# A change to a kernel

A Trainium2 kernel in Tile for eight cores. Each change is traced through the code before it is run; then its result is given, and at the end why.

## The kernel

This version passes the check below. Parts that the changes do not touch are left out, as marked.

~~~python
# ... lines 1 to 3 stand in the diff
from concourse import mybir
F32 = mybir.dt.float32
BF = mybir.dt.bfloat16
I32 = mybir.dt.int32
ALU = mybir.AluOpType
ACT = mybir.ActivationFunctionType
AX = mybir.AxisListType
ALL8 = ("core_a", "core_b", "hbm")
MAGIC = 12582912.0
NT = 6
CH = 96
T = 72
TP = 80
def input_shard_spec():
# ... lines 18 to 47 stand in the diff
        ev2 = sb.tile([1, 8], F32, name="ev2")
        ev3 = sb.tile([1, 8], F32, name="ev3")
        ev4 = sb.tile([1, 8], F32, name="ev4")
        ev5 = sb.tile([1, 8], F32, name="ev5")
        ev6 = sb.tile([96, 8, 16], F32, name="ev6")
        x2all = sb.tile([128, 5, 192], BF, name="x2all")
        wpall = sb.tile([128, 8, 82], BF, name="wpall")
# ... lines 55 to 95 stand in the diff
        pid = Q.partition_id()
        Q.dma_start(out=jcol[:], in_=jt_d[bass.ds(pid, 1)].rearrange("o p j -> (o p) j"))
# ... lines 98 to 186 stand in the diff
            xT = sb.tile([96, 2, T], F32, name="xT")
            V.tensor_copy(out=xT[:], in_=tp[:])
# ... lines 189 to 252 stand in the diff
            S.activation(out=tq[:, 1], in_=qv[:, 1], func=ACT.Identity, scale=f1[0:96, 1:2], bias=mag[0:96, :])
# ... lines 254 to 279 stand in the diff
                    P.matmul(vt[:, c * 2 + i, :], lhsT=vpad[:, c, i, :], rhs=idb[0:96, 0:96], start=True, stop=True)
            S.copy(out=VM[0:36, :, 0:336].rearrange("p b (i s) -> p b i s", s=112)[:, :, :, 0:16],
                   in_=vt[0:36, :, 0:48].rearrange("p b (i d) -> p b i d", d=16))
# ... lines 283 to 363 stand in the diff
            V.tensor_tensor(out=r[:], in0=r[:], in1=xq[:], op=ALU.add)
            st6 = sb.tile([96, 16], F32, name="st6")
            for c in range(2):
                V.bn_stats(out=st6[:, 6 * c:6 * c + 6], in_=r[:, c, :])
            V.tensor_reduce(out=st6[:, 12:14], in_=r[:], op=ALU.max, axis=AX.X)
            V.tensor_reduce(out=st6[:, 14:16], in_=r[:], op=ALU.min, axis=AX.X)
            w = xchg(5, ev6[:], st6[:], repeat="R p f -> S p R f")
            w()
# ... lines 372 to 381 stand in the diff
            V.tensor_reduce(out=gn[:], in_=ev6[:, :, 14:16].rearrange("p r f -> p f r"), op=ALU.min, axis=AX.X)
# ... lines 383 to 409 stand in the diff
            for k in range(2):
                P.transpose(tp[:, k, :], x2[:, 96 * k:96 * k + 96], idf[0:T, 0:T])
            x2T = sb.tile([96, 2, T], F32, name="x2T")
            V.tensor_copy(out=x2T[:], in_=tp[:])
            x2Tb = sb.tile([96, 2, T], BF, name="x2Tb")
            S.copy(out=x2Tb[:], in_=tp[:])
            lp = ptile([T, 128], F32, "mm", 3)
            for k in range(2):
                P.matmul(lp[:], lhsT=x2T[:, k, :], rhs=wgT[:, k, :], start=(k == 0), stop=(k == 1))
            sig = sb.tile([T, 128], F32, name="sig")
            S.activation(out=sig[:], in_=lp[:], func=ACT.Sigmoid)
            S.activation(out=dum[0:1, 1:2], in_=sig[0:1, 0:1], func=ACT.Silu)
            V.tensor_tensor(out=chs[:, 0:128], in0=sig[:], in1=ebias[:], op=ALU.add)
            mx8 = sb.tile([T, 8], F32, name="mx8")
            V.max(out=mx8[:], in_=chs[:])
            rep = sb.tile([T, 130], F32, name="rep")
            V.match_replace(out=rep[:], in_to_replace=mx8[:], in_values=chs[:], imm_value=-3.0e38)
            msk = sb.tile([T, 128], BF, name="msk")
            V.tensor_tensor(out=msk[:], in0=rep[:, 0:128], in1=chs[:, 0:128], op=ALU.not_equal)
            tpm = ptile([128, T], BF)
            P.transpose(tpm[:], msk[:], idb[0:T, 0:T])
            big = sb.tile([128, T], F32, name="big")
            S.activation(out=big[:], in_=tpm[:], func=ACT.Identity, scale=1100.0, bias=n1024[:])
            cs = sb.tile([128, T], F32, name="cs")
            V.tensor_tensor_scan(out=cs[:], data0=oneT[:], data1=tpm[:], initial=0.0, op0=ALU.mult, op1=ALU.add)
            G.tensor_copy(out=wp_[:, 80:81], in_=cs[:, T - 1:T])
            V.tensor_tensor(out=wp_[:, 0:T], in0=cs[:], in1=big[:], op=ALU.min)
            wpo = xchg(7, wpall[:], wp_[:], repeat="R p f -> S p R f")
            wsel = sb.tile([T, 128], F32, name="wsel")
            wsum = sb.tile([T, 1], F32, name="wsum")
            V.scalar_tensor_tensor(out=wsel[:], in0=sig[:], scalar=1.0, in1=msk[:], op0=ALU.mult, op1=ALU.mult, accum_out=wsum[:])
            V.tensor_scalar(out=wsum[:], in0=wsum[:], scalar1=1e-20, scalar2=None, op0=ALU.add)
            V.reciprocal(out=wsum[:], in_=wsum[:])
            wselb = sb.tile([T, 128], BF, name="wselb")
            V.tensor_scalar(out=wselb[:], in0=wsel[:], scalar1=wsum[:], scalar2=2.5, op0=ALU.mult, op1=ALU.mult)
            tpw = ptile([128, T], BF)
            P.transpose(tpw[:], wselb[:], idb[0:T, 0:T])
            S.copy(out=ww_[:, 0:T], in_=tpw[:])
            www = xchg(8, wwall[:], ww_[:], repeat="R p f -> S p R f")
        with tc.psum_pool(name="psB", bufs=1) as ps:
            def ptile(shape, dt, tag, bufs=1):
                return ps.tile(shape, dt, tag=tag, bufs=bufs, name=tag)
            acc = [ptile([128, 512], F32, f"acc{i}") for i in range(2)]
            sint = sb.tile([116, 8, T], BF, name="sint")
            for hf in range(2):
                gp = ptile([116, 4, CH], F32, "g")
                up = ptile([116, 4, CH], F32, "u")
                for w_, dst in ((wsg, gp), (wsu, up)):
                    for m in range(4):
                        st = (2 * hf + m // 2) * 232 + m % 2
                        for k in range(2):
                            P.matmul(dst[:, m, 0:T], lhsT=w_[:, k, st:st + 231:2], rhs=x2Tb[:, k, :], start=(k == 0), stop=(k == 1))
                sg = sb.tile([116, 4, CH], BF, name=f"ssg{hf}")
                S.activation(out=sg[:, :, 0:T], in_=gp[:, :, 0:T], func=ACT.Silu)
                V.tensor_tensor(out=sint[:, hf * 4:hf * 4 + 4, :], in0=up[:, :, 0:T], in1=sg[:, :, 0:T], op=ALU.mult)
            yp = ptile([T, 200], F32, "y", 2)
            for m in range(8):
                P.matmul(yp[:, 0:192], lhsT=sint[:, m, :], rhs=wsd[:, m // 2, 192 * (m % 2):192 * (m % 2) + 192], start=(m == 0), stop=(m == 7))
            hsh = sb.tile([T, 192], F32, name="hsh")
            wpo()
            cnt = wpall[:, :, 80]
            tot = sb.tile([128, 1], F32, name="tot")
            V.tensor_reduce(out=tot[:], in_=cnt, op=ALU.add, axis=AX.X)
            ab = sb.tile([128, 2], BF, name="ab")
            V.tensor_tensor(out=ab[:], in0=tot[:].to_broadcast([128, 2]), in1=thr2[:], op=ALU.is_gt)
            ip = ptile([128, 2], F32, "y", 2)
            P.matmul(ip[:], lhsT=tri, rhs=ab[:], start=True, stop=False, skip_group_check=True)
            P.matmul(ip[:, 1:2], lhsT=oneb, rhs=ab[:, 0:1], start=False, stop=True, skip_group_check=True)
            idx = sb.tile([128, 2], F32, name="idx")
            V.tensor_tensor(out=idx[:], in0=ip[:], in1=ab[:], op=ALU.mult)
            sel = sb.tile([128, 2, NT], BF, name="sel")
            V.tensor_tensor(out=sel[:], in0=jcol[:].unsqueeze(1).to_broadcast([128, 2, NT]), in1=idx[:].unsqueeze(2).to_broadcast([128, 2, NT]), op=ALU.is_equal)
            ep = ptile([1, NT], F32, "y", 2)
            P.matmul(ep[:], lhsT=iotae, rhs=sel[:, 0, :], start=True, stop=False)
            P.matmul(ep[:], lhsT=iotae, rhs=sel[:, 1, :], start=False, stop=True)
# ... lines 485 to 487 left out
            for j in range(NT):
                a = sb.tile([96, 2, 928], BF, name=f"wgu{j}")
                b = sb.tile([116, 2, 384], BF, name=f"wdn{j}")
                e = Q.value_load(ei[0:1, j:j + 1], min_val=0, max_val=127)
                Q.dma_start(out=a[:], in_=wgu_d[bass.ds(e, 1)].rearrange("o (k p) f -> p (o k) f", k=2))
                Q.dma_start(out=b[:], in_=wd_d[bass.ds(e, 1)].rearrange("o (a p b) f -> p (o a) (b f)", a=2, b=2))
# ... lines 494 to 496 left out
            V.tensor_tensor(out=s2[:, 0, :], in0=sel[:, 0, :], in1=sel[:, 1, :], op=ALU.add)
            V.tensor_scalar(out=s2[:, 1, :], in0=sel[:, 1, :], scalar1=-96.0, scalar2=None, op0=ALU.mult)
            inc = sb.tile([128, 8], F32, name="inc")
            V.tensor_tensor_scan(out=inc[:], data0=oneT[:, 0:8], data1=cnt, initial=0.0, op0=ALU.mult, op1=ALU.add)
            off = sb.tile([128, 8], BF, name="off")
            V.tensor_tensor(out=off[:], in0=inc[:], in1=cnt, op=ALU.subtract)
            wmr = sb.tile([128, 2, 5, 8, 16], BF, name="wmr")
            S.copy(out=wmr[:, 0], in_=wpall[:, :, 0:80].rearrange("p r (t q) -> p t r q", q=16))
            www()
            G.tensor_copy(out=wmr[:, 1], in_=wwall[:].rearrange("p r (t q) -> p t r q", q=16))
            op_ = ptile([8, NT], F32, "y", 2)
            P.matmul(op_[:], lhsT=off[:], rhs=s2[:, 0, :], start=True, stop=False)
            P.matmul(op_[:], lhsT=oneb[:, 0:8], rhs=s2[:, 1, :], start=False, stop=True)
            offs = sb.tile([8, NT], BF, name="offs")
            V.tensor_copy(out=offs[:], in_=op_[:])
            pcp = ptile([128, 5, NT], F32, "y", 2)
            pc = sb.tile([128, 2, 5, NT], BF, name="pc")
            for t in range(5):
                P.matmul(pcp[:, t, :], lhsT=wmr[:, 0, t].rearrange("p r q -> p (r q)"), rhs=s2[:, 0, :], start=True, stop=False)
                P.matmul(pcp[:, t, :], lhsT=rind, rhs=offs[:], start=False, stop=True)
            V.tensor_copy(out=pc[:, 0], in_=pcp[:])
            pcw = ptile([128, 5, NT], F32, "y", 2)
# ... lines 519 to 521 left out
            V.tensor_tensor(out=hsh[:], in0=yp[:, 0:192], in1=h1[:], op=ALU.add)
            wx2()
            st_ = {}
            def mk_O(j):
                O = sb.tile([128, 5, CH], BF, name=f"O{j}")
                V.tensor_tensor(out=O[:], in0=slot.unsqueeze(1).to_broadcast([128, 5, CH]),
                                in1=pc[:, 0, :, j:j + 1].to_broadcast([128, 5, CH]), op=ALU.is_equal)
                st_[j] = {"O": O}
            def gather(j):
                O = st_[j]["O"]
                xg = ptile([96, 200], F32, "xg")
                for k in range(2):
                    for t in range(5):
                        P.matmul(xg[:, 96 * k:96 * k + 96], lhsT=x2all[:, t, 96 * k:96 * k + 96], rhs=O[:, t, :], start=(t == 0), stop=(t == 4))
# ... lines 536 to 542 left out
            def transp(j):
                O = st_[j]["O"]
                otp = ptile([CH, 5, 128], BF, "ot")
                for t in range(5):
                    P.transpose(otp[:, t, :], O[:, t, :], idb)
                OT = sb.tile([CH, 5, 128], BF, name=f"OT{j}")
                S.copy(out=OT[:], in_=otp[:])
                st_[j]["OT"] = OT
            def gateup(j):
                xgs = st_[j]["xgs"]
                gp = ptile([116, 4, CH], F32, "g")
                up = ptile([116, 4, CH], F32, "u")
                for gi, dst in ((0, gp), (1, up)):
                    for m in range(4):
                        st = gi * 464 + (m // 2) * 232 + m % 2
                        for k in range(2):
                            P.matmul(dst[:, m, :], lhsT=wgu[j][:, k, st:st + 231:2], rhs=xgs[:, k, :], start=(k == 0), stop=(k == 1))
# ... lines 560 to 562 left out
                V.tensor_tensor(out=it[:], in0=up[:], in1=sg[:], op=ALU.mult)
                st_[j]["it"] = it
            def down(j):
                it = st_[j]["it"]
                yp = ptile([CH, 200], F32, "y", 2)
                for m in range(4):
                    P.matmul(yp[:, 0:192], lhsT=it[:, m, :], rhs=wdn[j][:, m // 2, 192 * (m % 2):192 * (m % 2) + 192], start=(m == 0), stop=(m == 3))
                ys = sb.tile([CH, 192], BF, name=f"ys{j}")
                S.activation(out=ys[:], in_=yp[:, 0:192], func=ACT.Copy, scale=st_[j]["wsl"][:])
# ... lines 572 to 596 left out
            S.copy(out=part[:, 2:4, :].rearrange("p a b -> p (a b)"), in_=acc[1][:, 0:384])
            V.tensor_copy(out=part[:, 4, 0:128], in_=acc[0][:, 384:512])
            V.tensor_copy(out=part[:, 4, 128:192], in_=acc[1][:, 384:448])
            w = xchg(9, rcv[:], part[:], rearrange="R (S q) t c -> S (t q) R c", sizes={"q": 16})
            w()
            fp = ptile([TP, 192], F32, "xg")
            for r_ in range(8):
                P.matmul(fp[:], lhsT=idb[0:TP, 0:TP], rhs=rcv[:, r_, :], start=(r_ == 0), stop=(r_ == 7))
# ... lines 605 to 608 left out
        Q.dma_start(out=outs[0].rearrange("(r b) t f -> (b t) r f", b=2), in_=fin[:])
~~~

## The check

Each version is built for the chip and then run in the instruction-level simulator with its race detector on. The run must end, and the outputs must be finite and agree with the reference within bounds. A version can fail by a data race, a semaphore race, a deadlock, NaN or inf, wrong values, a read of memory that it has not written, or a refusal by the build. The simulator fills memory that was never written with NaN and refuses most reads of bytes that still belong to an earlier tile. Tile gives a tile its slot at its first write; tiles of one tag take their slots in the order in which the code first writes them, while other ready work may be reordered; a deadlock over slots is found when the kernel is built. The race detector takes semaphore waits and drains, with what follows from them, as order. Queue order serves between TensorE's matmuls and transposes, except in the row-tile case below; on another engine it does not order a compute instruction's write after an earlier compute instruction's read, whatever the distance. It also counts as data races, when nothing orders them, two engines on one PSUM bank and 32-partition quadrant, reads included; two matmuls from different row tiles of one tiling mode into one bank and quadrant; and two Pool instructions in which different Q7 cores both read or both write the same 16 partitions, the cores being counted from each operand's start partition. A wait on an engine's compute instruction covers its earlier compute instructions. Most reads of SBUF or PSUM bytes last written under another tensor's name are refused, padding included.

## Change 1, to the kernel above

~~~diff
--- before.py
+++ after.py
@@ -1,3 +1,4 @@
+import contextlib
 import numpy as np
 import ml_dtypes
 import concourse.bass as bass
@@ -18,30 +19,33 @@
     return {"x": (ALL8, None, None, None)}
 def _consts():
     bf = ml_dtypes.bfloat16
-    cf = np.zeros((128, 136), np.float32)
-    cf[:, 0:128] = np.eye(128)
+    ca = np.eye(128, dtype=np.float32)
+    cb = np.zeros((128, 560), np.float32)
+    cb[:, 0:128] = np.triu(np.ones((128, 128)), 0)
+    cb[:, 128:256] = 1.0
+    for r in range(8):
+        cb[r, 256 + 16 * r:256 + 16 * r + 16] = 1.0
+    cb[:, 384:480] = np.arange(1, 97)[None, :]
+    cb[:, 480] = np.arange(128)
     for h in range(6):
-        cf[16 * h:16 * h + 16, 128 + h] = 1.0
-    cb = np.zeros((128, 128 * 4 + 96 + 2), np.float32)
-    cb[:, 0:128] = np.eye(128)
-    cb[:, 128:256] = np.triu(np.ones((128, 128)), 0)
-    cb[:, 256:384] = 1.0
-    for r in range(8):
-        cb[r, 384 + 16 * r:384 + 16 * r + 16] = 1.0
-    cb[:, 512:608] = np.arange(1, 97)[None, :]
-    cb[:, 608] = np.arange(128)
+        cb[16 * h:16 * h + 16, 481 + h] = 1.0
+    for img in range(2):
+        for a in range(6):
+            for b in range(6):
+                row = ((a // 3) * 2 + b // 3) * 9 + (a % 3) * 3 + b % 3
+                cb[row, 488 + img * 36 + a * 6 + b] = 1.0
+    cb[36, 488:560] = 1.0
     jt = np.zeros((8, 128, NT), np.float32)
     for p in range(8):
         jt[p] = (p + 1 + 8 * np.arange(NT))[None, :]
-    return cf, cb.astype(bf), jt
+    return ca.astype(bf), cb.astype(bf), jt
 def kernel(tc, ins, outs):
     nc = tc.nc
-    cf_np, cb_np, jt_np = _consts()
-    cf_d = nc.inline_tensor(cf_np, name="cst_f")
+    ca_np, cb_np, jt_np = _consts()
+    ca_d = nc.inline_tensor(ca_np, name="cst_a")
     cb_d = nc.inline_tensor(cb_np, name="cst_b")
     jt_d = nc.inline_tensor(jt_np, name="cst_j")
     V, S, P, G, Q = nc.vector, nc.scalar, nc.tensor, nc.gpsimd, nc.sync
-    import contextlib
     with contextlib.ExitStack() as es:
         sb = es.enter_context(tc.sbuf_pool(name="sb", bufs=1))
         ev1 = sb.tile([1, 8, 4], F32, name="ev1")
@@ -55,41 +59,42 @@
         wwall = sb.tile([128, 8, 80], BF, name="wwall")
         rcv = sb.tile([TP, 8, 192], BF, name="rcv")
         fin = sb.tile([T, 8, 192], BF, name="fin")
-        cc = es.enter_context(tc.collective(
-            replica_groups=[list(range(8))],
-            shared_outs=[ev1[:], ev2[:], ev3[:], ev4[:], ev5[:], ev6[:], x2all[:], wpall[:], wwall[:], rcv[:], fin[:]], sems=11))
-        sems = list(cc.sems)
-        def xchg(k, out, in_, **kw):
-            inc = cc.remote_dma_broadcast_einops(out, in_, remote_sem=sems[k], **kw)
-            return lambda: cc.wait_inc(sems[k], inc, acquire=[out])
         x = ins["x"]
-        xs = sb.tile([96, 12, 96], BF, name="xs")
-        for b in range(2):
-            for c in range(3):
-                src = x[b, c].rearrange("(f k) w -> k f w", k=16)
-                for a in range(2):
-                    (Q if a == 0 else S).dma_start(out=xs[32 * c + a:32 * c + 32:2, 6 * b:6 * b + 6, 0:88], in_=src[:, :, 8 * a:8 * a + 88])
+        ptab = ins["L0_tok_pos_table"]
+        wgu_d, wd_d = ins["L0_ffn_W_gate_up"], ins["L0_ffn_W_down"]
+        xs = sb.tile([48, 12, 96], BF, name="xs")
+        def load_x(eng, b, c):
+            eng.dma_start(out=xs[16 * c:16 * c + 16, 6 * b:6 * b + 6, :], in_=x[b, c].rearrange("(f k) w -> k f w", k=16))
+        pos = sb.tile([37, 192], BF, name="pos")
+        def load_pos(eng, k, k2):
+            st = k * 512 + k2 * 16
+            src = ptab[st:st + 480, :].rearrange("(l r) c -> l r c", r=160)[:, 0:11:5, :]
+            eng.dma_start(out=pos[(2 * k + k2) * 9:(2 * k + k2) * 9 + 9, :], in_=src)
+        wz = sb.tile([128, 512], BF, name="wz")
+        V.memset(wz[:], 0.0)
         cw = sb.tile([96, 2, 768], BF, name="cw")
+        ca = sb.tile([128, 128], BF, name="ca")
+        cb = sb.tile([128, 560], BF, name="cb")
+        win = sb.tile([96, 6, 192], BF, name="win")
+        wout = sb.tile([96, 2, 192], BF, name="wout")
         Q.dma_start(out=cw[:], in_=ins["L0_tok_conv_w"].rearrange("(t p) c k q -> p t (c k q)", p=96))
-        cb = sb.tile([128, 610], BF, name="cb")
+        S.dma_start(out=ca[:], in_=ca_d[:, :])
+        load_x(G, 0, 0)
+        Q.dma_start(out=win[:], in_=ins["L0_attn_w_in"].rearrange("(p t) c -> p t c", t=6))
+        load_x(S, 0, 1)
+        load_x(G, 0, 2)
+        load_x(S, 1, 0)
+        load_x(G, 1, 1)
+        load_x(S, 1, 2)
+        Q.dma_start(out=wout[:], in_=ins["L0_attn_w_out"].rearrange("(p t) c -> p t c", t=2))
         S.dma_start(out=cb[:], in_=cb_d[:, :])
-        cf = sb.tile([128, 136], F32, name="cf")
-        S.dma_start(out=cf[:], in_=cf_d[:, :])
-        win = sb.tile([96, 6, 192], BF, name="win")
-        Q.dma_start(out=win[:], in_=ins["L0_attn_w_in"].rearrange("(t p) c -> p t c", p=96))
-        wout = sb.tile([96, 2, 192], BF, name="wout")
-        S.dma_start(out=wout[:], in_=ins["L0_attn_w_out"].rearrange("(t p) c -> p t c", p=96))
-        pos = sb.tile([36, 192], BF, name="pos")
-        ptab = ins["L0_tok_pos_table"]
-        ids = [0, 5, 10, 16, 21, 26]
-        for a in range(6):
-            for c in range(2):
-                st = ids[a] * 32 + c * 16
-                (Q if a % 2 else S).dma_start(out=pos[a * 6 + c * 3:a * 6 + c * 3 + 3], in_=ptab[st:st + 11:5, :])
-        cbias = sb.tile([1, 192], BF, name="cbias")
-        Q.dma_start(out=cbias[:], in_=ins["L0_tok_conv_b"].rearrange("(o c) -> o c", o=1))
+        load_pos(Q, 0, 0)
+        load_pos(Q, 0, 1)
+        load_pos(G, 1, 0)
+        load_pos(S, 1, 1)
+        Q.dma_start(out=pos[36:37, :], in_=ins["L0_tok_conv_b"].rearrange("(o c) -> o c", o=1))
         wg = sb.tile([128, 192], BF, name="wg")
-        S.dma_start(out=wg[:], in_=ins["L0_ffn_Wg"][:, :])
+        Q.dma_start(out=wg[:], in_=ins["L0_ffn_Wg"][:, :])
         ebias = sb.tile([T, 128], BF, name="ebias")
         Q.dma_start(out=ebias[:], in_=ins["L0_ffn_e_bias"].rearrange("(o c) -> o c", o=1).broadcast_to([T, 128]))
         jcol = sb.tile([128, NT], F32, name="jcol")
@@ -98,89 +103,117 @@
         wsg = sb.tile([96, 2, 928], BF, name="wsg")
         Q.dma_start(out=wsg[:], in_=ins["L0_ffn_Wsg"].rearrange("(k p) f -> p k f", k=2))
         wsu = sb.tile([96, 2, 928], BF, name="wsu")
-        S.dma_start(out=wsu[:], in_=ins["L0_ffn_Wsu"].rearrange("(k p) f -> p k f", k=2))
+        Q.dma_start(out=wsu[:], in_=ins["L0_ffn_Wsu"].rearrange("(k p) f -> p k f", k=2))
         wsd = sb.tile([116, 4, 384], BF, name="wsd")
         Q.dma_start(out=wsd[:], in_=ins["L0_ffn_Wsd"].rearrange("(a p b) f -> p a (b f)", a=4, b=2))
-        idb = cb[:, 0:128]
-        tri = cb[:, 128:256]
-        oneb = cb[:, 256:384]
-        rind = cb[0:8, 384:512]
-        slot = cb[:, 512:608]
-        iotae = cb[:, 608:609]
-        idf = cf[:, 0:128]
-        hm = cf[:, 128:134]
+        cc = es.enter_context(tc.collective(
+            replica_groups=[list(range(8))],
+            shared_outs=[ev1[:], ev2[:], ev3[:], ev4[:], ev5[:], ev6[:], x2all[:], wpall[:], wwall[:], rcv[:], fin[:]], sems=11))
+        sems = list(cc.sems)
+        def xchg(k, out, in_, **kw):
+            inc = cc.remote_dma_broadcast_einops(out, in_, remote_sem=sems[k], **kw)
+            return lambda: cc.wait_inc(sems[k], inc, acquire=[out])
+        idb = ca[:]
+        tri = cb[:, 0:128]
+        oneb = cb[:, 128:256]
+        rind = cb[0:8, 256:384]
+        slot = cb[:, 384:480]
+        iotae = cb[:, 480:481]
+        pos2 = cb[0:37, 488:560]
         onef = sb.tile([1, 128], F32, name="onef")
-        V.memset(onef[:], 1.0)
+        V.memset(onef[:], 1.0 / 127.0)
+        o127 = sb.tile([1, 128], F32, name="o127")
+        V.memset(o127[:], 127.0)
+        on2 = sb.tile([2, 128], F32, name="on2")
+        V.memset(on2[:], 1.0)
         mag = sb.tile([128, 1], F32, name="mag")
         V.memset(mag[:], MAGIC)
-        mhalf = sb.tile([128, 2], F32, name="mhalf")
-        G.memset(mhalf[:], -0.5)
+        n1024 = sb.tile([128, 1], F32, name="n1024")
+        V.memset(n1024[:], -1024.0)
+        thr2 = sb.tile([128, 2], F32, name="thr2")
+        V.memset(thr2[:, 0:1], 0.5)
+        V.memset(thr2[:, 1:2], 96.5)
+        dum = sb.tile([1, 4], F32, name="dum")
+        V.memset(dum[:], 0.0)
         vpad = sb.tile([96, 2, 2, 128], BF, name="vpad")
-        G.memset(vpad[:], 0.0)
+        V.memset(vpad[:], 0.0)
+        apad = sb.tile([108, 4, 2, 64], BF, name="apad")
+        V.memset(apad[:], 0.0)
         VM = sb.tile([128, 4, 384], BF, name="VM")
-        G.memset(VM[:], 0.0)
-        apad = sb.tile([108, 4, 2, 64], BF, name="apad")
-        G.memset(apad[:], 0.0)
+        V.memset(VM[:], 0.0)
+        st1 = sb.tile([128, 4], F32, name="st1")
+        V.memset(st1[:], 1e-8)
+        st3 = sb.tile([128, 1], F32, name="st3")
+        V.memset(st3[:], 3.0e38)
         x2b = sb.tile([TP, 192], BF, name="x2b")
-        G.memset(x2b[:], 0.0)
+        V.memset(x2b[:], 0.0)
         wp_ = sb.tile([128, 82], BF, name="wp_")
-        G.memset(wp_[:], -1024.0)
+        V.memset(wp_[:], -1024.0)
         ww_ = sb.tile([128, 80], BF, name="ww_")
-        G.memset(ww_[:], 0.0)
+        V.memset(ww_[:], 0.0)
         oneT = sb.tile([128, T], F32, name="oneT")
-        G.memset(oneT[:], 1.0)
+        V.memset(oneT[:], 1.0)
         chs = sb.tile([T, 130], F32, name="chs")
-        G.memset(chs[:], 3.0e38)
-        n1024 = sb.tile([128, 1], F32, name="n1024")
-        G.memset(n1024[:], -1024.0)
-        thr2 = sb.tile([128, 2], F32, name="thr2")
-        G.memset(thr2[:, 0:1], 0.5)
-        G.memset(thr2[:, 1:2], 96.5)
-        dum = sb.tile([1, 2], F32, name="dum")
-        wgu_d, wd_d = ins["L0_ffn_W_gate_up"], ins["L0_ffn_W_down"]
+        V.memset(chs[:], 3.0e38)
+        idft = sb.tile([128, 128], F32, name="idft")
+        G.tensor_copy(out=idft[:], in_=ca[:])
+        idf = idft[:]
+        hmt = sb.tile([96, 6], F32, name="hmt")
+        G.tensor_copy(out=hmt[:], in_=cb[0:96, 481:487])
+        S.activation(out=dum[0:1, 2:3], in_=dum[0:1, 3:4], func=ACT.Exp)
         with tc.psum_pool(name="psA", bufs=1) as ps:
             def ptile(shape, dt=F32, tag="tp", bufs=3):
                 return ps.tile(shape, dt, tag=tag, bufs=bufs, name=tag)
-            def bcast_row(row, n, name):
-                o = ptile([128, n], F32, "st", 2)
-                P.matmul(o[:], lhsT=onef[:], rhs=row, start=True, stop=True)
-                return o
-            def colmax(st, p, n, name):
-                tp = ptile([n, p], F32, "st", 2)
-                P.transpose(tp[:], st, idf[0:p, 0:p])
+            def heat(n, src):
+                wps = ptile([128, 512], F32, "st", 2)
+                for _ in range(n):
+                    P.matmul(wps[:], lhsT=src[:, 0:128], rhs=src[:], start=True, stop=True)
+            heat(8, wz)
+            def colred(st, n, op, name):
+                tp = ptile([n, 128], F32, "st", 2)
+                P.transpose(tp[:], st, idf)
                 r = sb.tile([n, 1], F32, name=name)
-                V.tensor_reduce(out=r[:], in_=tp[:], op=ALU.max, axis=AX.X)
+                V.tensor_reduce(out=r[:], in_=tp[:], op=op, axis=AX.X)
                 return r
-            cT = sb.tile([96, 8, 192], BF, name="cT")
-            for hf in range(2):
-                tp = ptile([96, 4, 192], BF)
+            def bcred(row, mul, f, op, name):
+                o = ptile([128, 8 * f], F32, "st", 2)
+                P.matmul(o[:], lhsT=mul[:], rhs=row, start=True, stop=True)
+                g = sb.tile([128, f], F32, name=name)
+                V.tensor_reduce(out=g[:], in_=o[:].rearrange("p (r f) -> p f r", r=8), op=op, axis=AX.X)
+                return g
+            def recip(a, n, name):
+                r = sb.tile([128, n], F32, name=name)
+                V.reciprocal(out=r[:], in_=a)
+                return r
+            cwp = sb.tile([96, 2, 16, 48], BF, name="cwp")
+            V.tensor_copy(out=cwp[:, 0], in_=cw[:, 0].rearrange("p (r k) -> p k r", k=16))
+            S.copy(out=cwp[:, 1], in_=cw[:, 1].rearrange("p (r k) -> p k r", k=16))
+            cT = sb.tile([48, 16, 192], BF, name="cT")
+            for g4 in range(4):
+                tp = ptile([48, 4, 192], BF)
                 for kk in range(4):
                     for t in range(2):
-                        P.transpose(tp[:, kk, t * 96:t * 96 + 96], cw[:, t, hf * 4 + kk::8], idb[0:96, 0:96])
-                (V.tensor_copy if hf else S.copy)(out=cT[:, hf * 4:hf * 4 + 4, :], in_=tp[:])
+                        P.transpose(tp[:, kk, t * 96:t * 96 + 96], cwp[:, t, g4 * 4 + kk, :], idb[0:96, 0:96])
+                (S.copy if g4 % 2 else V.tensor_copy)(out=cT[:, g4 * 4:g4 * 4 + 4, :], in_=tp[:])
             xsf = xs[:].rearrange("p r w -> p (r w)")
-            pos2 = sb.tile([36, 2, 36], BF, name="pos2")
-            G.tensor_copy(out=pos2[:, 0, :], in_=idb[0:36, 0:36])
-            G.tensor_copy(out=pos2[:, 1, :], in_=idb[0:36, 0:36])
             hps = ptile([T, 192], F32, "mm", 3)
-            P.matmul(hps[:], lhsT=oneb[0:1, 0:T], rhs=cbias[:], start=True, stop=False)
-            P.matmul(hps[:], lhsT=pos2[:].rearrange("p a b -> p (a b)"), rhs=pos[:], start=False, stop=False)
-            for k in range(8):
-                P.matmul(hps[:], lhsT=xsf[:, k::16], rhs=cT[:, k, :], start=False, stop=(k == 7))
+            for k in range(16):
+                P.matmul(hps[:], lhsT=xsf[:, k::16], rhs=cT[:, k, :], start=(k == 0), stop=False)
+            P.matmul(hps[:], lhsT=pos2, rhs=pos[:], start=False, stop=True)
             h0 = sb.tile([T, 192], F32, name="h0")
             V.tensor_copy(out=h0[:], in_=hps[:])
-            def layernorm(h, out, nm):
+            def rsqrt(out, var):
+                G.tensor_scalar(out=out, in0=var, scalar1=1e-5, scalar2=-0.5, op0=ALU.add, op1=ALU.pow)
+            def layernorm(h, hsrc, out, nm):
                 st = sb.tile([T, 6], F32, name=nm + "st")
-                V.bn_stats(out=st[:], in_=h)
+                V.bn_stats(out=st[:], in_=hsrc)
                 mv = sb.tile([T, 2], F32, name=nm + "mv")
                 V.bn_aggr(out=mv[:], in_=st[:])
-                ve = sb.tile([T, 1], F32, name=nm + "ve")
-                V.tensor_scalar(out=ve[:], in0=mv[:, 1:2], scalar1=1e-5, scalar2=None, op0=ALU.add)
                 rs = sb.tile([T, 1], F32, name=nm + "rs")
-                G.tensor_tensor(out=rs[:], in0=ve[:], in1=mhalf[0:T, 0:1], op=ALU.pow)
+                rsqrt(rs[:], mv[:, 1:2])
                 V.tensor_scalar(out=out, in0=h, scalar1=mv[:, 0:1], scalar2=rs[:], op0=ALU.subtract, op1=ALU.mult)
             xl = sb.tile([T, 192], F32, name="xl")
-            layernorm(h0[:], xl[:], "ln1")
+            layernorm(h0[:], h0[:], xl[:], "ln1")
             tp = ptile([96, 2, T], F32)
             for c in range(2):
                 P.transpose(tp[:, c, :], xl[:, c * 96:c * 96 + 96], idf[0:T, 0:T])
@@ -189,64 +222,47 @@
             wmx = sb.tile([96, 2], F32, name="wmx")
             V.tensor_reduce(out=wmx[:, 0:1], in_=win[:].rearrange("p a b -> p (a b)"), op=ALU.max, axis=AX.X, apply_absolute_value=True)
             V.tensor_reduce(out=wmx[:, 1:2], in_=wout[:].rearrange("p a b -> p (a b)"), op=ALU.max, axis=AX.X, apply_absolute_value=True)
-            wm2 = colmax(wmx[:], 96, 2, "wm2")
+            tp = ptile([2, 96], F32, "st", 2)
+            P.transpose(tp[:], wmx[:], idf[0:96, 0:96])
+            wm2 = sb.tile([2, 1], F32, name="wm2")
+            V.tensor_reduce(out=wm2[:], in_=tp[:], op=ALU.max, axis=AX.X)
             wdiag = sb.tile([2, 2], F32, name="wdiag")
             V.tensor_scalar(out=wdiag[:], in0=idf[0:2, 0:2], scalar1=wm2[:], scalar2=None, op0=ALU.mult)
-            on2 = sb.tile([2, 128], F32, name="on2")
-            V.memset(on2[:], 1.0)
             wb = ptile([128, 2], F32, "st", 2)
             P.matmul(wb[:], lhsT=on2[:], rhs=wdiag[:], start=True, stop=True)
             sw = sb.tile([128, 2], F32, name="sw")
             V.tensor_scalar(out=sw[:], in0=wb[:], scalar1=1e-8, scalar2=1.0 / 127.0, op0=ALU.max, op1=ALU.mult)
-            isw = sb.tile([128, 2], F32, name="isw")
-            V.reciprocal(out=isw[:], in_=sw[:])
-            wt_ = sb.tile([96, 6, 192], F32, name="wt_")
-            S.activation(out=wt_[:], in_=win[:], func=ACT.Identity, scale=isw[0:96, 0:1], bias=mag[0:96, :])
-            wi = sb.tile([96, 6, 192], BF, name="wi")
-            V.tensor_scalar(out=wi[:], in0=wt_[:], scalar1=MAGIC, scalar2=None, op0=ALU.subtract)
-            wt2_ = sb.tile([96, 2, 192], F32, name="wt2_")
-            S.activation(out=wt2_[:], in_=wout[:], func=ACT.Identity, scale=isw[0:96, 1:2], bias=mag[0:96, :])
-            wo = sb.tile([96, 2, 192], BF, name="wo")
-            V.tensor_scalar(out=wo[:], in0=wt2_[:], scalar1=MAGIC, scalar2=None, op0=ALU.subtract)
+            isw = recip(sw[:], 2, "isw")
+            G.tensor_scalar(out=st1[96:128, 0:3], in0=isw[96:128, 0:1].to_broadcast([32, 3]), scalar1=1e-8, scalar2=None, op0=ALU.mult)
+            wq = sb.tile([96, 2, 576], F32, name="wq")
             wT = sb.tile([96, 2, 576], F32, name="wT")
             for c in range(2):
                 tp = ptile([96, 6, 96], BF)
                 for t in range(6):
-                    P.transpose(tp[:, t, :], wi[:, t, c * 96:c * 96 + 96], idb[0:96, 0:96])
-                S.copy(out=wT[:, c, :], in_=tp[:].rearrange("p a b -> p (a b)"))
+                    P.transpose(tp[:, t, :], win[:, t, c * 96:c * 96 + 96], idb[0:96, 0:96])
+                S.activation(out=wq[:, c].rearrange("k (p t) -> k t p", t=6), in_=tp[:], func=ACT.Identity, scale=isw[0:96, 0:1], bias=mag[0:96, :])
+                V.tensor_scalar(out=wT[:, c], in0=wq[:, c], scalar1=MAGIC, scalar2=None, op0=ALU.subtract)
+            woq = sb.tile([96, 2, 192], F32, name="woq")
             woT = sb.tile([96, 2, 192], BF, name="woT")
             tp = ptile([96, 2, 2, 96], BF)
             for c in range(2):
                 for t in range(2):
-                    P.transpose(tp[:, c, t, :], wo[:, t, c * 96:c * 96 + 96], idb[0:96, 0:96])
-            S.copy(out=woT[:].rearrange("p a b -> p (a b)"), in_=tp[:].rearrange("p a b c -> p (a b c)"))
+                    P.transpose(tp[:, c, t, :], wout[:, t, c * 96:c * 96 + 96], idb[0:96, 0:96])
+            S.activation(out=woq[:].rearrange("k c (p t) -> k c t p", t=2), in_=tp[:], func=ACT.Identity, scale=isw[0:96, 1:2], bias=mag[0:96, :])
+            G.tensor_scalar(out=woT[:], in0=woq[:], scalar1=MAGIC, scalar2=None, op0=ALU.subtract)
             wgT = sb.tile([96, 2, 128], F32, name="wgT")
-            tp = ptile([96, 2, 128], BF)
-            for k in range(2):
-                P.transpose(tp[:, k, :], wg[:, 96 * k:96 * k + 96], idb[:, :])
-            S.copy(out=wgT[:].rearrange("p a b -> p (a b)"), in_=tp[:].rearrange("p a b -> p (a b)"))
             qk = ptile([96, 6, T], F32, "mm", 3)
             for t in range(6):
                 for c in range(2):
                     P.matmul(qk[:, t, :], lhsT=wT[:, c, t * 96:t * 96 + 96], rhs=xT[:, c, :], start=(c == 0), stop=(c == 1))
-            st1 = sb.tile([96, 4], F32, name="st1")
-            V.tensor_reduce(out=st1[:, 3:4], in_=xT[:].rearrange("p a b -> p (a b)"), op=ALU.max, axis=AX.X, apply_absolute_value=True)
-            V.tensor_reduce(out=st1[:, 0:3], in_=qk[:].rearrange("p (g t) n -> p g (t n)", g=3), op=ALU.max, axis=AX.X, apply_absolute_value=True)
-            m1 = colmax(st1[:], 96, 4, "m1")
-            w = xchg(0, ev1[:].rearrange("o r p -> o (r p)"), m1[:], repeat="R p f -> S f (R p)")
-            w()
-            b1 = bcast_row(ev1[:].rearrange("o r p -> o (r p)"), 32, "b1")
-            g1 = sb.tile([128, 4], F32, name="g1")
-            V.tensor_reduce(out=g1[:], in_=b1[:].rearrange("p (r f) -> p f r", r=8), op=ALU.max, axis=AX.X)
-            sc1 = sb.tile([128, 4], F32, name="sc1")
-            V.tensor_scalar(out=sc1[:, 0:3], in0=g1[:, 0:3], scalar1=sw[:, 0:1], scalar2=1e-8, op0=ALU.mult, op1=ALU.max)
-            V.tensor_scalar(out=sc1[:, 3:4], in0=g1[:, 3:4], scalar1=1e-8, scalar2=None, op0=ALU.max)
-            s1 = sb.tile([128, 4], F32, name="s1")
-            V.tensor_scalar(out=s1[:], in0=sc1[:], scalar1=1.0 / 127.0, scalar2=None, op0=ALU.mult)
-            r1 = sb.tile([128, 4], F32, name="r1")
-            V.reciprocal(out=r1[:], in_=s1[:])
-            f1 = sb.tile([128, 3], F32, name="f1")
-            V.tensor_scalar(out=f1[:], in0=r1[:, 0:3], scalar1=sw[:, 0:1], scalar2=None, op0=ALU.mult)
+            V.tensor_reduce(out=st1[0:96, 3:4], in_=xT[:].rearrange("p a b -> p (a b)"), op=ALU.max, axis=AX.X, apply_absolute_value=True)
+            V.tensor_reduce(out=st1[0:96, 0:3], in_=qk[:].rearrange("p (g t) n -> p g (t n)", g=3), op=ALU.max, axis=AX.X, apply_absolute_value=True)
+            m1 = colred(st1[:], 4, ALU.max, "m1")
+            e1 = ev1[:].rearrange("o r p -> o (r p)")
+            w = xchg(0, e1, m1[:], repeat="R p f -> S f (R p)")
+            w()
+            g1 = bcred(e1, onef, 4, ALU.max, "g1")
+            f1 = recip(g1[:], 4, "f1")
             tq = sb.tile([96, 3, 2, T], F32, name="tq")
             qv = qk[:].rearrange("p (g t) n -> p g t n", g=3)
             V.tensor_scalar(out=tq[:, 0], in0=qv[:, 0], scalar1=f1[0:96, 0:1], scalar2=MAGIC, op0=ALU.mult, op1=ALU.add)
@@ -254,26 +270,30 @@
             S.activation(out=tq[:, 2], in_=qv[:, 2], func=ACT.Identity, scale=f1[0:96, 2:3], bias=mag[0:96, :])
             qm = sb.tile([96, 2, 2, 6, 36], BF, name="qm")
             for h in range(6):
-                V.tensor_scalar(out=qm[:, :, :, h, :], in0=tq[:, 0].rearrange("p c (i n) -> p c i n", i=2), scalar1=MAGIC, scalar2=hm[0:96, h:h + 1], op0=ALU.subtract, op1=ALU.mult)
+                V.tensor_scalar(out=qm[:, :, :, h, :], in0=tq[:, 0].rearrange("p c (i n) -> p c i n", i=2), scalar1=MAGIC, scalar2=hmt[:, h:h + 1], op0=ALU.subtract, op1=ALU.mult)
             ki = sb.tile([96, 2, T], BF, name="ki")
-            V.tensor_scalar(out=ki[:], in0=tq[:, 1], scalar1=MAGIC, scalar2=None, op0=ALU.subtract)
+            G.tensor_scalar(out=ki[:], in0=tq[:, 1], scalar1=MAGIC, scalar2=None, op0=ALU.subtract)
             for d in range(2):
                 G.tensor_scalar(out=vpad[:, :, :, 64 * d:64 * d + 36], in0=tq[:, 2].rearrange("p c (i n) -> p c i n", i=2),
                                 scalar1=MAGIC, scalar2=None, op0=ALU.subtract)
+            s1 = sb.tile([128, 4], F32, name="s1")
+            G.tensor_scalar(out=s1[:, 0:3], in0=g1[:, 0:3], scalar1=sw[:, 0:1], scalar2=None, op0=ALU.mult)
+            sqk = sb.tile([128, 1], F32, name="sqk")
+            V.tensor_scalar(out=sqk[:], in0=s1[:, 0:1], scalar1=s1[:, 1:2], scalar2=0.25, op0=ALU.mult, op1=ALU.mult)
+            rqk = recip(sqk[:], 1, "rqk")
+            st2 = sb.tile([128, 1], F32, name="st2")
+            G.tensor_scalar(out=st2[:], in0=rqk[:], scalar1=1e-8, scalar2=None, op0=ALU.mult)
             sp = ptile([108, 8, 36], F32, "mm", 3)
             for c in range(2):
                 for i in range(2):
                     for t3 in range(2):
                         P.matmul(sp[:, (c * 2 + i) * 2 + t3, :], lhsT=qm[:, c, i, 3 * t3:3 * t3 + 3, :].rearrange("p h n -> p (h n)"),
                                  rhs=ki[:, c, 36 * i:36 * i + 36], start=True, stop=True)
-            st2 = sb.tile([108, 1], F32, name="st2")
-            V.tensor_reduce(out=st2[:], in_=sp[:].rearrange("p a b -> p (a b)"), op=ALU.max, axis=AX.X, apply_absolute_value=True)
-            m2 = colmax(st2[:], 108, 1, "m2")
+            V.tensor_reduce(out=st2[0:108, :], in_=sp[:].rearrange("p a b -> p (a b)"), op=ALU.max, axis=AX.X, apply_absolute_value=True)
+            m2 = colred(st2[:], 1, ALU.max, "m2")
             w = xchg(1, ev2[:], m2[:], repeat="R p f -> S p (R f)")
             rowm = sb.tile([108, 8], F32, name="rowm")
             V.tensor_reduce(out=rowm[:], in_=sp[:], op=ALU.max, axis=AX.X)
-            sqk = sb.tile([128, 1], F32, name="sqk")
-            V.tensor_scalar(out=sqk[:], in0=s1[:, 0:1], scalar1=s1[:, 1:2], scalar2=0.25, op0=ALU.mult, op1=ALU.mult)
             vt = ptile([128, 4, 96], F32, "mm", 3)
             for c in range(2):
                 for i in range(2):
@@ -283,81 +303,86 @@
             S.copy(out=VM[64:100, :, 48:384].rearrange("p b (i s) -> p b i s", s=112)[:, :, :, 0:16],
                    in_=vt[64:100, :, 48:96].rearrange("p b (i d) -> p b i d", d=16))
             xq = sb.tile([96, 2, T], F32, name="xq")
-            G.tensor_scalar(out=xq[:], in0=xT[:], scalar1=r1[0:96, 3:4], scalar2=MAGIC, op0=ALU.mult, op1=ALU.add)
-            G.tensor_scalar(out=xq[:], in0=xq[:], scalar1=MAGIC, scalar2=s1[0:96, 3:4], op0=ALU.subtract, op1=ALU.mult)
-            w()
-            def scale_from(evt, mult_ap, nm):
-                b = bcast_row(evt, 8, nm + "b")
-                g = sb.tile([128, 1], F32, name=nm + "g")
-                V.tensor_reduce(out=g[:], in_=b[:], op=ALU.max, axis=AX.X)
-                s_ = sb.tile([128, 1], F32, name=nm + "s")
-                if mult_ap is None:
-                    V.tensor_scalar(out=s_[:], in0=g[:], scalar1=1e-8, scalar2=1.0 / 127.0, op0=ALU.max, op1=ALU.mult)
-                else:
-                    V.tensor_scalar(out=g[:], in0=g[:], scalar1=mult_ap, scalar2=1e-8, op0=ALU.mult, op1=ALU.max)
-                    V.tensor_scalar(out=s_[:], in0=g[:], scalar1=1.0 / 127.0, scalar2=None, op0=ALU.mult)
-                f = sb.tile([128, 1], F32, name=nm + "f")
-                V.reciprocal(out=f[:], in_=s_[:])
-                if mult_ap is not None:
-                    V.tensor_scalar(out=f[:], in0=f[:], scalar1=mult_ap, scalar2=None, op0=ALU.mult)
-                return s_, f
-            ss, f2 = scale_from(ev2[:], sqk[:], "q2")
+            G.tensor_scalar(out=xq[:], in0=xT[:], scalar1=f1[0:96, 3:4], scalar2=MAGIC, op0=ALU.mult, op1=ALU.add)
+            G.tensor_scalar(out=xq[:], in0=xq[:], scalar1=MAGIC, scalar2=g1[0:96, 3:4], op0=ALU.subtract, op1=ALU.mult)
+            tp = ptile([96, 2, 128], BF)
+            for k in range(2):
+                P.transpose(tp[:, k, :], wg[:, 96 * k:96 * k + 96], idb[:, :])
+            S.copy(out=wgT[:], in_=tp[:])
+            w()
+            g2 = bcred(ev2[:], onef, 1, ALU.max, "g2")
+            f2 = recip(g2[:], 1, "f2")
+            ss = sb.tile([128, 1], F32, name="ss")
             S1 = sb.tile([108, 8, 36], F32, name="S1")
-            S.activation(out=S1[:], in_=sp[:], func=ACT.Identity, scale=f2[0:108, :], bias=mag[0:108, :])
+            Ex = sb.tile([108, 8, 36], F32, name="Ex")
+            sm = sb.tile([108, 8], F32, name="sm")
             rmx = sb.tile([108, 8], F32, name="rmx")
+            H = [slice(0, 4), slice(4, 8)]
+            for hf in H:
+                S.activation(out=S1[:, hf], in_=sp[:, hf], func=ACT.Identity, scale=f2[0:108, :], bias=mag[0:108, :])
             V.tensor_scalar(out=rmx[:], in0=rowm[:], scalar1=f2[0:108, :], scalar2=MAGIC, op0=ALU.mult, op1=ALU.add)
-            V.tensor_tensor(out=S1[:], in0=S1[:], in1=rmx[:].unsqueeze(2).to_broadcast([108, 8, 36]), op=ALU.subtract)
-            Ex = sb.tile([108, 8, 36], F32, name="Ex")
-            S.activation(out=Ex[:], in_=S1[:], func=ACT.Exp, scale=ss[0:108, :])
-            sm = sb.tile([108, 8], F32, name="sm")
-            V.tensor_reduce(out=sm[:], in_=Ex[:], op=ALU.add, axis=AX.X)
+            G.tensor_scalar(out=ss[:], in0=g2[:], scalar1=sqk[:], scalar2=None, op0=ALU.mult)
+            for hf in H:
+                V.tensor_tensor(out=S1[:, hf], in0=S1[:, hf], in1=rmx[:, hf].unsqueeze(2).to_broadcast([108, 4, 36]), op=ALU.subtract)
+                S.activation(out=Ex[:, hf], in_=S1[:, hf], func=ACT.Exp, scale=ss[0:108, :])
+            for hf in H:
+                V.tensor_reduce(out=sm[:, hf], in_=Ex[:, hf], op=ALU.add, axis=AX.X)
+            V.tensor_reduce(out=st3[0:108, :], in_=sm[:], op=ALU.min, axis=AX.X)
+            m3 = colred(st3[:], 1, ALU.min, "m3")
+            w = xchg(2, ev3[:], m3[:], repeat="R p f -> S p (R f)")
             rs = sb.tile([108, 8], F32, name="rs")
             V.reciprocal(out=rs[:], in_=sm[:])
-            st3 = sb.tile([108, 1], F32, name="st3")
-            V.tensor_reduce(out=st3[:], in_=rs[:], op=ALU.max, axis=AX.X)
-            m3 = colmax(st3[:], 108, 1, "m3")
-            w = xchg(2, ev3[:], m3[:], repeat="R p f -> S p (R f)")
             V.tensor_tensor(out=Ex[:], in0=Ex[:], in1=rs[:].unsqueeze(2).to_broadcast([108, 8, 36]), op=ALU.mult)
             w()
-            sa, f3 = scale_from(ev3[:], None, "q3")
-            V.tensor_scalar(out=Ex[:], in0=Ex[:], scalar1=f3[0:108, :], scalar2=MAGIC, op0=ALU.mult, op1=ALU.add)
-            V.tensor_scalar(out=apad[:, :, :, 0:36], in0=Ex[:].rearrange("p (b t) k -> p b t k", t=2), scalar1=MAGIC, scalar2=None, op0=ALU.subtract)
+            f3 = bcred(ev3[:], o127, 1, ALU.min, "f3")
             tp = ptile([128, 4, 108], BF)
-            for b in range(4):
-                P.transpose(tp[:, b, :], apad[:, b].rearrange("p t k -> p (t k)"), idb[0:108, 0:108])
             aT = sb.tile([128, 4, 108], BF, name="aT")
-            V.tensor_copy(out=aT[:], in_=tp[:])
+            for q2 in range(2):
+                V.tensor_scalar(out=apad[:, 2 * q2:2 * q2 + 2, :, 0:36], in0=Ex[:, 4 * q2:4 * q2 + 4].rearrange("p (b t) k -> p b t k", t=2),
+                                scalar1=f3[0:108, :], scalar2=128.0, op0=ALU.mult, op1=ALU.add)
+                for b in (2 * q2, 2 * q2 + 1):
+                    P.transpose(tp[:, b, :], apad[:, b].rearrange("p t k -> p (t k)"), idb[0:108, 0:108])
+            V.tensor_scalar(out=aT[:], in0=tp[:], scalar1=-128.0, scalar2=None, op0=ALU.add)
+            sa = recip(f3[:], 1, "sa")
+            sav = sb.tile([128, 1], F32, name="sav")
+            V.tensor_scalar(out=sav[:], in0=sa[:], scalar1=s1[:, 2:3], scalar2=None, op0=ALU.mult)
+            rav = recip(sav[:], 1, "rav")
+            st4 = sb.tile([128, 1], F32, name="st4")
+            G.tensor_scalar(out=st4[:], in0=rav[:], scalar1=1e-8, scalar2=None, op0=ALU.mult)
             cp = ptile([96, 2, T], F32, "mm", 3)
             for c in range(2):
                 for i in range(2):
                     for h in range(3):
                         P.matmul(cp[:, c, 36 * i:36 * i + 36], lhsT=VM[:, c * 2 + i, h * 96:h * 96 + 96],
                                  rhs=aT[:, c * 2 + i, h * 36:h * 36 + 36], start=(h == 0), stop=(h == 2))
-            st4 = sb.tile([96, 1], F32, name="st4")
-            V.tensor_reduce(out=st4[:], in_=cp[:].rearrange("p a b -> p (a b)"), op=ALU.max, axis=AX.X, apply_absolute_value=True)
-            m4 = colmax(st4[:], 96, 1, "m4")
+            V.tensor_reduce(out=st4[0:96, :], in_=cp[:].rearrange("p a b -> p (a b)"), op=ALU.max, axis=AX.X, apply_absolute_value=True)
+            m4 = colred(st4[:], 1, ALU.max, "m4")
             w = xchg(3, ev4[:], m4[:], repeat="R p f -> S p (R f)")
-            sav = sb.tile([128, 1], F32, name="sav")
-            V.tensor_scalar(out=sav[:], in0=sa[:], scalar1=s1[:, 2:3], scalar2=None, op0=ALU.mult)
-            w()
-            sc, f4 = scale_from(ev4[:], sav[:], "q4")
-            S.activation(out=dum[0:1, 0:1], in_=sc[0:1, :], func=ACT.Sigmoid)
+            w()
+            g4 = bcred(ev4[:], onef, 1, ALU.max, "g4")
+            f4 = recip(g4[:], 1, "f4")
             ct = sb.tile([96, 2, T], F32, name="ct")
             V.tensor_scalar(out=ct[:], in0=cp[:], scalar1=f4[0:96, :], scalar2=MAGIC, op0=ALU.mult, op1=ALU.add)
             ci = sb.tile([96, 2, T], BF, name="ci")
             V.tensor_scalar(out=ci[:], in0=ct[:], scalar1=MAGIC, scalar2=None, op0=ALU.subtract)
+            sco = sb.tile([128, 1], F32, name="sco")
+            V.tensor_scalar(out=sco[:], in0=g4[:], scalar1=sav[:], scalar2=sw[:, 1:2], op0=ALU.mult, op1=ALU.mult)
+            rco = recip(sco[:], 1, "rco")
+            st5 = sb.tile([128, 1], F32, name="st5")
+            G.tensor_scalar(out=st5[:], in0=rco[:], scalar1=1e-8, scalar2=None, op0=ALU.mult)
+            S.activation(out=dum[0:1, 0:1], in_=sco[0:1, :], func=ACT.Sigmoid)
             yp = ptile([96, 2, T], F32, "mm", 3)
             for t in range(2):
                 for c in range(2):
                     P.matmul(yp[:, t, :], lhsT=woT[:, c, t * 96:t * 96 + 96], rhs=ci[:, c, :], start=(c == 0), stop=(c == 1))
-            st5 = sb.tile([96, 1], F32, name="st5")
-            V.tensor_reduce(out=st5[:], in_=yp[:].rearrange("p a b -> p (a b)"), op=ALU.max, axis=AX.X, apply_absolute_value=True)
-            m5 = colmax(st5[:], 96, 1, "m5")
+            V.tensor_reduce(out=st5[0:96, :], in_=yp[:].rearrange("p a b -> p (a b)"), op=ALU.max, axis=AX.X, apply_absolute_value=True)
+            m5 = colred(st5[:], 1, ALU.max, "m5")
             w = xchg(4, ev5[:], m5[:], repeat="R p f -> S p (R f)")
-            sco = sb.tile([128, 1], F32, name="sco")
-            V.tensor_scalar(out=sco[:], in0=sc[:], scalar1=sw[:, 1:2], scalar2=None, op0=ALU.mult)
-            w()
-            sy, f5 = scale_from(ev5[:], sco[:], "q5")
+            w()
+            g5 = bcred(ev5[:], onef, 1, ALU.max, "g5")
+            f5 = recip(g5[:], 1, "f5")
+            sy = sb.tile([128, 1], F32, name="sy")
+            G.tensor_scalar(out=sy[:], in0=g5[:], scalar1=sco[:], scalar2=None, op0=ALU.mult)
             r = sb.tile([96, 2, T], F32, name="r")
             V.tensor_scalar(out=r[:], in0=yp[:], scalar1=f5[0:96, :], scalar2=MAGIC, op0=ALU.mult, op1=ALU.add)
             V.tensor_scalar(out=r[:], in0=r[:], scalar1=MAGIC, scalar2=sy[0:96, :], op0=ALU.subtract, op1=ALU.mult)
@@ -372,10 +397,8 @@
             mv = sb.tile([96, 2, 2], F32, name="mv")
             for c in range(2):
                 V.bn_aggr(out=mv[:, c, :], in_=ev6[:, :, 6 * c:6 * c + 6])
-            ve6 = sb.tile([96, 2], F32, name="ve6")
-            V.tensor_scalar(out=ve6[:], in0=mv[:, :, 1], scalar1=1e-5, scalar2=None, op0=ALU.add)
             rs6 = sb.tile([96, 2], F32, name="rs6")
-            G.tensor_tensor(out=rs6[:], in0=ve6[:], in1=mhalf[0:96, :], op=ALU.pow)
+            rsqrt(rs6[:], mv[:, :, 1])
             gx = sb.tile([96, 2], F32, name="gx")
             V.tensor_reduce(out=gx[:], in_=ev6[:, :, 12:14].rearrange("p r f -> p f r"), op=ALU.max, axis=AX.X)
             gn = sb.tile([96, 2], F32, name="gn")
@@ -383,27 +406,31 @@
             V.tensor_tensor(out=gx[:], in0=gx[:], in1=mv[:, :, 0], op=ALU.subtract)
             V.tensor_tensor(out=gn[:], in0=mv[:, :, 0], in1=gn[:], op=ALU.subtract)
             V.tensor_tensor(out=gx[:], in0=gx[:], in1=gn[:], op=ALU.max)
-            V.tensor_tensor(out=gx[:], in0=gx[:], in1=rs6[:], op=ALU.mult)
-            st7 = sb.tile([96, 1], F32, name="st7")
-            V.tensor_reduce(out=st7[:], in_=gx[:], op=ALU.max, axis=AX.X)
-            m7 = colmax(st7[:], 96, 1, "m7")
-            b7 = bcast_row(m7[:], 1, "b7")
+            gs = sb.tile([96, 2], F32, name="gs")
+            V.tensor_tensor(out=gs[:], in0=gx[:], in1=rs6[:], op=ALU.mult)
+            tp7 = ptile([1, 2, 96], F32, "st", 2)
+            for c in range(2):
+                P.transpose(tp7[:, c, :], gs[:, c:c + 1], idf[0:96, 0:96])
+            m7 = sb.tile([1, 1], F32, name="m7")
+            V.tensor_reduce(out=m7[:], in_=tp7[:].rearrange("o c p -> o (c p)"), op=ALU.max, axis=AX.X)
+            b7 = ptile([128, 1], F32, "st", 2)
+            P.matmul(b7[:], lhsT=onef[:], rhs=m7[:], start=True, stop=True)
+            rn = sb.tile([96, 2, T], F32, name="rn")
+            for c in range(2):
+                V.tensor_scalar(out=rn[:, c], in0=r[:, c], scalar1=mv[:, c, 0:1], scalar2=rs6[:, c:c + 1], op0=ALU.subtract, op1=ALU.mult)
             s7 = sb.tile([128, 1], F32, name="s7")
-            V.tensor_scalar(out=s7[:], in0=b7[:], scalar1=1e-8, scalar2=1.0 / 127.0, op0=ALU.max, op1=ALU.mult)
-            f7 = sb.tile([128, 1], F32, name="f7")
-            V.reciprocal(out=f7[:], in_=s7[:])
-            rn = sb.tile([96, 2, T], F32, name="rn")
-            for c in range(2):
-                V.tensor_scalar(out=rn[:, c], in0=r[:, c], scalar1=mv[:, c, 0:1], scalar2=rs6[:, c:c + 1], op0=ALU.subtract, op1=ALU.mult)
+            V.tensor_scalar(out=s7[:], in0=b7[:], scalar1=1e-8 / 127.0, scalar2=None, op0=ALU.max)
+            f7 = recip(s7[:], 1, "f7")
             V.tensor_scalar(out=rn[:], in0=rn[:], scalar1=f7[0:96, :], scalar2=MAGIC, op0=ALU.mult, op1=ALU.add)
-            V.tensor_scalar(out=rn[:], in0=rn[:], scalar1=MAGIC, scalar2=s7[0:96, :], op0=ALU.subtract, op1=ALU.mult)
+            rq = sb.tile([96, 2, T], BF, name="rq")
+            V.tensor_scalar(out=rq[:], in0=rn[:], scalar1=MAGIC, scalar2=None, op0=ALU.subtract)
             hp = ptile([T, 192], F32, "mm", 3)
             for c in range(2):
-                P.transpose(hp[:, 96 * c:96 * c + 96], rn[:, c, :], idf[0:96, 0:96])
+                P.matmul(hp[:, 96 * c:96 * c + 96], lhsT=rq[:, c, :], rhs=idb[0:96, 0:96], start=True, stop=True)
             h1 = sb.tile([T, 192], F32, name="h1")
-            V.tensor_tensor(out=h1[:], in0=hp[:], in1=h0[:], op=ALU.add)
+            V.scalar_tensor_tensor(out=h1[:], in0=hp[:], scalar=s7[0:T, :], in1=h0[:], op0=ALU.mult, op1=ALU.add)
             x2 = sb.tile([T, 192], F32, name="x2")
-            layernorm(h1[:], x2[:], "ln2")
+            layernorm(h1[:], h1[:], x2[:], "ln2")
             S.copy(out=x2b[0:T, :], in_=x2[:])
             wx2 = xchg(6, x2all[:], x2b[:], repeat="R (t q) c -> S (R q) t c", sizes={"q": 16})
             tp = ptile([96, 2, T], F32)
~~~

### Trace

1. The hunks, in order.
 - Constants: `cf` and the old `cb` become `ca` (identity, BF) and `cb` [128,560], which gains a head mask at 481:487 and a position selector at 488:560.
 - Loads: `xs` is [48,12,96], `pos` is [37,192] with the conv bias in row 36; `win` and `wout` use `(p t)`; DMAs move among Q, S and G; `tc.collective` moves below the loads.
 - Setup: `onef` is 1/127, `o127` is new, memsets move to V, `idft` and `hmt` come from G copies, and `heat` writes tag "st".
 - Conv: 16 steps of K=48 plus one selector matmul.
 - Weights: transposed first, then quantised.
 - Scales: `colred`/`bcred`/`recip`, with padded `st1` to `st5`.
 - Attention: softmax in halves, `apad` with a 128 offset.
 - Tail: `tp7`, integer `rq`, `h1` by `scalar_tensor_tensor`.

2. Does the conv still pair the same elements? `xs` partition 16c+k holds image row 16f+k; six loads fill 3*16 partitions, 2*6 rows and all 96 columns. `xsf[:, k::16]` gives 1152/16 = 72 columns. `cw` is indexed c*256+kr*16+q; `"p (r k) -> p k r"` with k=16 gives r = 16c+kr, which is the `xs` partition. Transposes of [96,48] fill `tp` [48,4,192] BF, 1536 bytes, inside a bank; g4 = 0..3 fill k = 0..15. K agrees at 48.

3. Position rows. The old ids times 32 are 0,160,320,512,672,832. `st = k * 512 + k2 * 16`, with l in 0..2 at stride 160 and r in {0,5,10}, gives the same set. The last call starts at 528 and slices to 1008. The old code read up to 832+16+10 = 858; the table's length is not printed, but 32 rows per id over an id range to 26, with 16-apart halves, fits 1024. Row order (2k+k2)*9+3l+r equals the constant's `((a // 3) * 2 + b // 3) * 9 + (a % 3) * 3 + b % 3`. Row 36 is 1.0 against the bias in `pos[36:37]`. All 37 rows are written.

4. The shape of that DMA: out is [9,192], in is [3,3,192]. Counts agree, 1728 each, and both end in a 192-element contiguous run. Whether the builder demands equal dims is not printed, and the Trainium skill does not say. It stays a residual risk, not a finding.

5. Weight order. `win[p,t]` is row 6p+t; `tp[:, t, :]` holds column p; the output view `"k (p t) -> k t p"` puts it back at 6p+t. `wout` does likewise with t=2. Rounding is elementwise, so transposing first changes nothing. `wT` stays F32 against F32 `xT`. ScalarE and VectorE read PSUM; G reads only `woq` in SBUF.

6. Scales. The old `f1` was sw*127/(max*sw), the new is 127/max through `onef`. The floor 1e-8 on max*sw becomes a floor 1e-8*isw on max, held in `st1[96:128, 0:3]`; column 3 keeps 1e-8 by memset. `colred` reads 128 rows: 0:96 from V, 96:128 from G and memset. `st2`, `st4`, `st5` are written whole by G before V overwrites 0:108 or 0:96. `s1[:, 3]` is never written; the reads are columns 0, 1 and 2 only, and `xq` uses `f1` and `g1` column 3.

7. Does the G write starting at partition 96 collide with other Pool cores? Counted from the start, cores 0 and 1 serve 96..127, while a 128-partition op uses cores 6 and 7 there. The earlier such op is `idft`; this op needs `isw`, through `wb`, from `wdiag`, which V computes from `idf`, so that copy is waited on. The next is `s1`, which needs `g1`, through the exchange, from `m1`, whose transpose reads `st1`. Between them `woT`, `ki`, `vpad` and `xq` (wherever they fall) use partitions 0..95 from start 0, with no overlap. Ordered on both sides.

8. `st3` padding of 3.0e38: transposition keeps it finite, and the min over 128 picks a real sum, at most 36. `bcred` with `o127` gives 127*min(sm), equal to 1/(max(rs)/127). The lost 1e-8 floor cannot bind since rs is at least 1/36.

9. The 128 offset. `Ex*f3+128` lies in 128..255, where BF spacing is 1, so the write rounds to an integer, halves to even, as MAGIC did. After the transpose, -128 is added. The unwritten `apad` columns 36:64 are 0, so `aT` partitions 36:64 and 100:128 become -128. Does that leak? `cp` contracts against `VM`, whose writes cover partitions 0:36 and 64:100; the rest is zero by `V.memset(VM[:], 0.0)`. The product is 0. The suspicion closes there.

10. Softmax halves. `S1`, `Ex` and `sm` slices 0:4 and 4:8 cover 8. `ss` is g2*sqk, the old scale. `sp` is read by V and S; Tile orders accesses to one bank by tracked dependencies. `sav`, `sco` and `sy` multiply as before.

11. Tail. `tp7` [1,2,96] receives two [96,1] transposes; `b7` is max/127, with the floor 1e-8/127. `rq` holds integers to 127, exact in BF. `hp` takes two `start=True` matmuls in one bank; by the PSUM page of the Trainium skill the second clears bits, not data, and the first group has ended. `h1` then scales by `s7[0:T, :]`, the same product.

12. Tags: "st" 2, "tp" 3, "mm" 3 make 8 banks. The "mm" order is `hps`, `qk`, `sp`, `vt`, `cp`, `yp`, `hp`; `cp` takes the slot `hps` left, `yp` that of `qk`, whose readers precede it. The "st" tiles are each consumed before the third. `heat` is written and never read, so it releases after its matmuls. The wg transposes sit in code order with no later dependency, so no cycle over slots shows.

13. Names: `mhalf`, `cf`, `hm`, `r1` and `sc1` are gone, and no printed line reads them. `dum[0:1, 3:4]` is zeroed before Exp. `hmt` is [96,6] F32. Moving the collective leaves every `xchg` after it. No G operand is in PSUM; pow already ran on G, now in `tensor_scalar`.

14. Weighed: no certain fault on the printed lines. The riskiest new access is the -128 in `aT`, closed by the zero rows of `VM`; the residual is the [9,192] against [3,3,192] DMA and pow in G's `tensor_scalar`. The forecast is a pass.

Verdict before the run: it passes the check (chance of passing: 77 in 100).

### Result

The version was refused by the build.

~~~text
AssertionError: tensor_scalar on nc.gpsimd: op0=add and op1=pow must each be one of bypass, add, subtract, mult, max, min, is_equal, is_gt, is_ge, is_le, is_lt, the Pool engine's TENSOR_SCALAR op set (neuron-cc: NCC_IXCG966 "Instruction engine check failed (Pool)"; a bit-vector op pair is a Vector-engine-only form there, NCC_IBIR766). not_equal and the bit-vector ops run on nc.vector.tensor_scalar; divide, pow, mod and abs_max on neither engine's tensor_scalar
~~~

## Trying a fix

The message says that a `tensor_scalar` on `nc.gpsimd` got op0=add and op1=pow, and that pow is outside the Pool engine's set and allowed in neither engine's `tensor_scalar`. The only printed line with that pair is the body of `rsqrt`, which change 1 added. It serves both `layernorm` calls and `rs6`. The old code added 1e-5 by `V.tensor_scalar` and then ran pow in `G.tensor_tensor` against `mhalf`, a form that built. Step 13 took the move of pow into `tensor_scalar` as harmless, and step 14 left it as a residual risk. A repair that keeps pow on G has to supply the exponent -0.5 as a tensor again and keep the add apart. Mending the helper cures all three calls; the other printed `G.tensor_scalar` lines use add, subtract or mult only.

~~~diff
--- before.py
+++ after.py
@@ -129,4 +129,6 @@
         mag = sb.tile([128, 1], F32, name="mag")
         V.memset(mag[:], MAGIC)
+        mhalf = sb.tile([128, 2], F32, name="mhalf")
+        V.memset(mhalf[:], -0.5)
         n1024 = sb.tile([128, 1], F32, name="n1024")
         V.memset(n1024[:], -1024.0)
@@ -204,5 +206,6 @@
             V.tensor_copy(out=h0[:], in_=hps[:])
             def rsqrt(out, var):
-                G.tensor_scalar(out=out, in0=var, scalar1=1e-5, scalar2=-0.5, op0=ALU.add, op1=ALU.pow)
+                V.tensor_scalar(out=out, in0=var, scalar1=1e-5, scalar2=None, op0=ALU.add)
+                G.tensor_tensor(out=out, in0=out, in1=mhalf[0:out.shape[0], 0:out.shape[1]], op=ALU.pow)
             def layernorm(h, hsrc, out, nm):
                 st = sb.tile([T, 6], F32, name=nm + "st")
~~~

The pow returns to the form that the passing kernel used, with shapes [72,1] and [96,2] inside `mhalf` [128,2]. The in-place step reads and writes the same elements, and Tile orders it after the add. The new tile costs 8 bytes of data per partition. The build stopped at an early helper, so a refusal or a race in the later attention and tail hunks may still be hidden; no such fault shows in the printed lines, so a pass is likelier. Chance of passing: 77 in 100.

The patched version passed the check.

The run confirms that pow is accepted in `G.tensor_tensor` and that the fused line was the only obstacle; it was not a run on a chip, and no run tested any other hunk alone. The patch cures the fault for the check. It gives up only the one-instruction form of `rsqrt`: the add is now a separate instruction on V, though it could also have stayed on G by itself.

## Why change 1 failed

The deciding rule comes from the message: each op of a `tensor_scalar` has to be in the set that its engine accepts for that instruction. Before change 1 these lines were protected by their form: `ve` and `ve6` came from an add alone, and pow was the op of a `tensor_tensor`, which the check on `tensor_scalar` does not cover.

On a chip. The build refuses this version, so no program exists and nothing reaches a chip.

The trace in hindsight. Step 13 went wrong: "pow already ran on G, now in `tensor_scalar`." It took legality from the engine and carried it over from one instruction to another. The printed diff shows the difference: the removed lines used pow only with `G.tensor_tensor`. Step 14 named the same op as a residual risk but still forecast a pass; its other residual, the [9,192] against [3,3,192] DMA, is kept unchanged in the patched version, which passes.

Step 12's "mm" order leaves out `lp`, which comes last, and its slot pairing is wrong: `vt`, the fourth tile of a tag with three slots, is the first that must reuse one, so by order of release `vt` follows `hps` and `cp` follows `qk`. This plays no part in the refusal.

To carry over. When two instructions are fused into one, check each ALU op against the op set of the new instruction on that engine; pow in `tensor_tensor` on Pool does not make pow legal in `tensor_scalar`.
